# A change to a kernel

A Trainium2 kernel in raw Bass for eight cores. Each change is traced through the code before it is run; then its result is given, and at the end why.

## The inputs

From the reference program:

~~~python
kernel_name = 'mk_conv_seq_d4_conv_nchw512_r2_236206'
~~~

The reference program's inputs, by name, type and shape, before any split over the cores:

~~~text
x: float32 [8, 256, 32, 32]
L0_conv_gn_w: float32 [256]
L0_conv_gn_b: float32 [256]
L0_conv_wq: float32 [256, 256]
L0_conv_bq: float32 [256]
L0_conv_wk: float32 [256, 256]
L0_conv_bk: float32 [256]
L0_conv_wv: float32 [256, 256]
L0_conv_bv: float32 [256]
L0_conv_wp: float32 [256, 256]
L0_conv_bp: float32 [256]
L1_conv_gn_gamma: float32 [256]
L1_conv_gn_beta: float32 [256]
L1_conv_wq: float32 [256, 256]
L1_conv_bq: float32 [256]
L1_conv_wk: float32 [256, 256]
L1_conv_bk: float32 [256]
L1_conv_wv: float32 [256, 256]
L1_conv_bv: float32 [256]
L1_conv_wp: float32 [256, 256]
L1_conv_bp: float32 [256]
L2_conv_Wq: float32 [32, 256]
L2_conv_bq: float32 [32]
L2_conv_Wk: float32 [32, 256]
L2_conv_bk: float32 [32]
L2_conv_Wv: float32 [256, 256]
L2_conv_bv: float32 [256]
L2_conv_gamma: float32 [1]
L3_conv_w_proj: float32 [256, 768]
L3_conv_b_proj: float32 [768]
L3_conv_w_out: float32 [256, 256]
L3_conv_b_out: float32 [256]
~~~

## The kernel

This version passes the check below. Parts that the changes do not touch are left out, as marked.

~~~python
from contextlib import ExitStack
import concourse.bass as bass
from concourse import mybir
F32 = mybir.dt.float32
F32R = mybir.dt.float32r
ALU = mybir.AluOpType
ACT = mybir.ActivationFunctionType
AX_X = mybir.AxisListType.X
CORES = 8
P = 128
C = 256
CT = C // P
N = 1024
NT = N // P
CH = 512
NCH = N // CH
TCH = CH // P
GROUPS = 32
GN_EPS = 1e-6
D = 32
H = 8
HG = P // D
NG = H // HG
ST = 3 * D
SCALE_C = float(C) ** -0.5
SCALE_D = float(D) ** -0.5
DMA = 16
VW = C + 2
BLK = NG * NCH
# ... lines 30 to 33 left out
SINGLES = NCH * PAIRS
# ... lines 35 to 37 left out
PV_BANK, DEN_BANK, MAX_BANK = 3, 4, 5
# ... lines 39 to 48 left out
SMALL = {}
for _l in range(2):
    for _name in ("gn_w", "gn_b", "bq", "bk", "bv", "bp"):
        SMALL[_l, _name] = (len(SMALL) * CT, CT)
_at = len(SMALL) * CT
for _key, _width in (((2, "bv"), CT), ((2, "gamma"), 1), ((2, "bq"), 1), ((2, "bk"), 1), ((3, "b"), 3 * NG), ((3, "b_out"), CT)):
# ... lines 55 to 57 left out
def build(nc, x, consts, small_dram, w_gn, w2, w3, out):
    ctx = ExitStack()
    with ctx:
        def sb(name, shape, dt=F32):
            return ctx.enter_context(nc.sbuf_tensor(name, shape, dt))
        def sem(name):
            return ctx.enter_context(nc.semaphore(name))
        def sems(name, n):
            return [sem(f"{name}{i}") for i in range(n)]
        banks = ctx.enter_context(nc.psum_tensor("banks", [P, 8, CH], F32))
        xa = sb("xa", [P, CT, N])
# ... lines 69 to 72 left out
        PB = 3
        probs = sb("probs", [P, PB, N])
        turned = sb("turned", [P, NCH, 2, NT, CH], F32R)
        q2, k2 = u_hi[0:ST, 0, :], u_hi[0:ST, 1, :]
        raw = sb("raw", [P, 2, 4, CT, C])
        u_w = [sb(f"u_w_{s}", [P, CT, C], F32R) for s in ("hi", "lo")]
        v_w = [sb(f"v_w_{s}", [P, CT, VW], F32R) for s in ("hi", "lo")]
# ... lines 80 to 88 left out
        out_w = sb("out_w", [P, CT, C])
        small = sb("small", [P, NS])
        ident_mean = sb("ident_mean", [P, 2, P])
        ident, gmean = ident_mean[:, 0, :], ident_mean[:, 1, :]
        ones = sb("ones", [P, D])
        bq_wide = sb("bq_wide", [P, 2, CT, P])
        u_b = sb("u_b", [P, 2, CT])
        o_b = sb("o_b", [P, 3, CT])
        t_b = sb("t_b", [P, 2])
        out_b = sb("out_b", [P, CT])
        def col(l, name):
            at, width = SMALL[l, name]
            return small[:, at:at + width]
        stats = sb("stats", [P, CT, NCH, 6])
        mv = sb("mv", [P, CT, 2])
        gm, dm, vv, ve = (sb(n, [P, CT]) for n in ("gm", "dm", "vv", "ve"))
# ... lines 105 to 107 left out
        rstd, gn_s, gn_t = (sb(n, [P, CT]) for n in ("rstd", "gn_s", "gn_t"))
        t_row, row_max, full_max, bias, den, rden = (sb(n, [P, NT]) for n in ("t_row", "row_max", "full_max", "bias", "den", "rden"))
        stacks = [[turned[:, g, 1 - part].rearrange("p (c h) n -> p c h n", c=NCH) for part in range(2)] for g in range(NG)]
        split_at = [a[:, t, :] for a in (u_hi, u_lo) for t in range(CT)]
        split_at += [v.rearrange("p (a j) c -> p a (j c)", a=2)[:, a, :] for v in (v_hi, v_lo) for a in range(2)]
        qk3 = [[(split_at[4 * g + 2 * part], split_at[4 * g + 2 * part + 1]) for part in range(2)] for g in range(NG)]
        v3 = raw[:, 0].rearrange("p a t c -> p (a t c)").rearrange("p (j c) -> p j c", j=NT)
        heads = raw[:, 1].rearrange("p a t c -> p (a t c)").rearrange("p (g n) -> p g n", g=NG)
        probs3 = [h.rearrange("p t n -> p (t n)"), probs[:, 0:2, :].rearrange("p b n -> p (b n)"), raw23[:, 0:HG * CH],
                  sb("probs3a", [P, HG * CH]), sb("probs3b", [P, HG * CH])]
        probs3 = [b.rearrange("p (h n) -> p h n", h=HG) for b in probs3]
        heads_raw = probs[:, 2, 0:CH]
        rden3 = sb("rden3", [P, CH])
        rden_turned = sb("rden_turned", [P, CH // D])
# ... lines 122 to 133 stand in the diff
        stats_made = sem("stats_made")
        mv_made, gmean_made, gvar_in, gvar_made, ve_made, rstd_made, norm_made = (
            sems(n, 2) for n in ("mv_made", "gmean_made", "gvar_in", "gvar_made", "ve_made", "rstd_made", "norm_made"))
        h_made = sems("h_made", 2)
        hi_done, lo_done = sems("hi_done", 4), sems("lo_done", 4)
        u_made, u_hi_done, u_lo_done = sems("u_made", 3), sems("u_hi_done", 3), sems("u_lo_done", 3)
        v_made, v_hi_done, v_lo_done, t_made = sems("v_made", 3), sems("v_hi_done", 3), sems("v_lo_done", 3), sems("t_made", 2)
        s_made, bias_set, exp_done, rden_done, p_done = (sems(n, 3) for n in ("s_made", "bias_set", "exp_done", "rden_done", "p_done"))
        turn_made, turned_hi, turned_lo = sems("turn_made", 3), sems("turned_hi", 3), sems("turned_lo", 3)
        acc_made, x_new = sems("acc_made", 3), sems("x_new", 3)
        unit_made, unit_hi, unit_full, unit_lo = sem("unit_made"), sem("unit_hi"), sem("unit_full"), sem("unit_lo")
        stacked, pool_stacked, ones_placed = sems("stacked", len(STACKS)), sem("pool_stacked"), sem("ones_placed")
        first_made, first_done = sem("first_made"), sem("first_done")
        max3_made, max3_done, head_max_made, rows_made, rows_done = (sem(n) for n in ("max3_made", "max3_done", "head_max_made", "rows_made", "rows_done"))
        rows_placed = sems("rows_placed", BLK)
        ring3_full, ring3_free, pv3_made, pv3_copied = sem("ring3_full"), sem("ring3_free"), sem("pv3_made"), sem("pv3_copied")
        sum3_done, sum3_used, den3_made = sem("sum3_done"), sem("sum3_used"), sem("den3_made")
        inverted, heads_div, proj_made, out_done, stored = (sem(n) for n in ("inverted", "heads_div", "proj_made", "out_done", "stored"))
        def tile(t):
            return slice(t * P, (t + 1) * P)
        def chunk(ch):
            return slice(ch * CH, (ch + 1) * CH)
        def pair(first):
            return banks[:, first:first + 2, :].rearrange("p a n -> p (a n)")
        def value_banks(j2):
            return 4 + 2 * (j2 % 2)
        def turned_half(part, it, half):
            return turned[:, it // TCH, part, half * TCH:(half + 1) * TCH, tile(it % TCH)]
        def turn_bank(half):
            return banks[:, 4 + half, :].rearrange("p (j n) -> p j n", n=P)
# ... lines 164 to 169 stand in the diff
        BESIDE = 2
        LATE = 1
        FIRST_BANK = 2
        START3 = [("unit", 2), ("unit", 3), ("unit", 4), ("unit", 5), ("first", 0), ("unit", 6), ("first", 1), ("unit", 7), ("first", 2),
                  ("unit", 8), ("first", 3), ("unit", 9), ("unit", 10)]
        def unit_bank(n):
            return banks[:, UNIT_BANKS[n % len(UNIT_BANKS)], :]
        def qk_before(n):
# ... lines 178 to 180 left out
        def stack_of(kind, g, ch):
            n = [k == kind and of == g and ch in chunks for k, of, chunks in STACKS].index(True)
            return stacked[n], 3 * DMA * (HG - POOL_HEADS if n == POOL_STACK else HG)
# ... lines 184 to 214 left out
        def stack(eng, n, of_group, done):
            kind, g, chunks = STACKS[n]
            part = "qk".index(kind)
            lo_row, at = (2, 1)[part], slice(chunks[0] * CH, (chunks[-1] + 1) * CH)
            eng.wait_ge(unit_lo, qk_before(unit_index(kind, g, chunks[-1]) + 1))
            for hd in of_group:
                for r in range(3):
                    src = qk3[g][part][r == lo_row][D * hd:D * (hd + 1), at]
                    dst = stacks[g][part][D * r:D * (r + 1), chunks[0]:chunks[-1] + 1, hd, :]
                    src = src.rearrange("p (c n) -> p c n", n=CH)
                    eng.dma_start(dst.bitcast(F32), src.bitcast(F32)).then_inc(done, DMA)
# ... lines 226 to 235 stand in the diff
            sp.dma_start(raw2, w2).then_inc(w2_loaded, DMA)
            sp.dma_start(raw3, w3[:, 0:3]).then_inc(w3_loaded, DMA)
            sp.dma_start(out_w[:, :, :], w3[:, 3]).then_inc(out_w_loaded, DMA)
            def place_rows(n):
                sp.wait_ge(*rows_copied(n))
                dst = stacks[n // NCH][0][ST:ST + 1, n % NCH, :, :].rearrange("p h (t q) -> p (h t) q", q=P)
                sp.dma_start(dst.bitcast(F32), max_rows[n % 2].bitcast(F32)).then_inc(rows_placed[n], DMA)
            for n in range(POOL_STACK):
                stack(sp, n, range(HG), stacked[n])
            stack(sp, POOL_STACK, range(POOL_HEADS, HG), stacked[POOL_STACK])
            place_rows(0)
            for n in range(POOL_STACK + 1, len(STACKS)):
                stack(sp, n, range(HG), stacked[n])
            for n in range(1, BLK):
                place_rows(n)
            for ch in range(NCH):
                for t in range(CT):
                    sp.wait_ge(out_done, CT * ch + t + 1)
                    sp.dma_start(out[:, t, chunk(ch)], xa[:, t, chunk(ch)]).then_inc(stored, DMA)
            sp.wait_ge(stored, DMA * NCH * CT)
        @block.tensor
        def _(pe):
            mm = nc.tensor.matmul
            def mm3(dst, lhs, rhs, first, last):
                for n, (i, j) in enumerate(((0, 0), (0, 1), (1, 0))):
                    ins = mm(dst, lhs[i], rhs[j], start=first and n == 0, stop=last and n == 2)
                return ins
            def halves(both, *at):
                return [b[at] for b in both]
            full = slice(0, P)
            h_both, u_both, v_both = (h_hi, h_lo), (u_hi, u_lo), (v_hi, v_lo)
            def make_u_weights(l):
                pe.wait_ge(wqk_loaded[l], DMA)
                if l:
                    pe.wait_ge(exp_done[l - 1], NT)
                for t in range(CT):
                    for m in range(CT):
                        ins = mm(banks[:, 0, t * C:(t + 1) * C], raw[:, l, 0, m, tile(t)], raw[:, l, 1, m, :], start=m == 0, stop=m == CT - 1)
                ins.then_inc(uw_made[l], 1)
            def make_v_weights(l, t):
                if t == 0:
                    pe.wait_ge(wvp_loaded[l], DMA)
                for m in range(CT):
                    mm(banks[:, VW_BANK + t, 0:C], raw[:, l, 2, m, tile(t)], raw[:, l, 3, m, :], start=m == 0, stop=m == CT - 1)
# ... lines 280 to 304 stand in the diff
            def group_variance(l):
                pe.wait_ge(gvar_in[l], 1)
                mm(banks[:, 6, 2 * CT:3 * CT], gmean, vv[:, :], start=True, stop=True).then_inc(gvar_made[l], 1)
            def convolve_u(l, k):
                which, ch = k % 2, k // 2
                if k == 0:
                    if l < 2:
                        pe.wait_ge(uw_lo_done[l], 1)
# ... lines 313 to 320 stand in the diff
                        for i in range(2):
                            mm(banks[:, k, :], u_w[i][:, t, tile(which)], h_hi[:, t, chunk(ch)], start=t == 0 and i == 0, stop=False)
                    for t in range(CT):
                        pe.wait_ge(lo_done[l], CT * ch + t + 1)
                        ins = mm(banks[:, k, :], u_w[0][:, t, tile(which)], h_lo[:, t, chunk(ch)], start=False, stop=t == CT - 1)
                else:
                    for t in range(CT):
                        pe.wait_ge(lo_done[l], CT * ch + t + 1)
                        ins = mm3(banks[0:ST, k, :], halves(qk_w2, full, which, t), halves(h_both, full, t, chunk(ch)), t == 0, t == CT - 1)
                ins.then_inc(u_made[l], 1)
            def convolve_values(l, j2):
                if j2 == 0 and l == 2:
                    pe.wait_ge(w2_lo, 2)
                if j2 == 0 and l < 2:
# ... lines 335 to 340 stand in the diff
                for e in range(2):
                    for t in range(CT):
                        ins = mm3(banks[:, value_banks(j2) + e, 0:width], halves(h_both, full, t, tile(2 * j2 + e)), halves(w, full, t),
                                  t == 0, t == CT - 1)
                ins.then_inc(v_made[l], 1)
            def scores(l, it):
                if it < 2:
                    pe.wait_ge(u_lo_done[l], 4)
                else:
                    pe.wait_ge(exp_done[l], it - 1)
                for half in range(NCH):
                    dst = banks[:, 2 * (it % 2) + half, :]
                    if l == 2:
                        ins = mm(dst, q2[:, tile(it)], k2[:, chunk(half)], start=True, stop=True)
                    else:
                        for t in range(CT):
                            ins = mm3(dst, halves(u_both, full, t, tile(it)), halves(h_both, full, t, chunk(half)), t == 0, t == CT - 1)
                ins.then_inc(s_made[l], 1)
            def turn(l, it):
                pe.wait_ge(p_done[l], it + 1)
                for half in range(NCH):
# ... lines 362 to 365 left out
                    for j in range(TCH):
                        ins = nc.tensor.transpose(turn_bank(half)[:, j, :], probs[:, it % PB, tile(half * TCH + j)], ident)
                    ins.then_inc(turn_made[l], 1)
            def weigh(l, ch, mt, keys):
                if keys[0] == 0:
                    if mt == 0:
                        pe.wait_ge(turned_lo[l], halves_turned(TCH * (ch + 1) - 1, NCH - 1))
                    if ch == 0:
                        pe.wait_ge(v_lo_done[l], NT // 2)
                    else:
                        pe.wait_ge(x_new[l], mt + 1)
                for jt in keys:
                    ins = mm3(banks[:, 6 + mt, :], halves(v_both, full, jt, tile(mt)), [turned[:, ch, part, jt, :] for part in range(2)],
                              jt == 0, jt == NT - 1)
                if keys[-1] == NT - 1:
                    ins.then_inc(acc_made[l], 1)
            def attend(l):
                all_keys, early, late = range(NT), range(NT // 2), range(NT // 2, NT)
                if l < 2:
                    for k in range(4):
# ... lines 386 to 391 stand in the diff
                    convolve_u(l, 0)
                    convolve_u(l, 1)
                    convolve_values(l, 0)
                    convolve_values(l, 1)
                    convolve_u(l, 2)
                    convolve_u(l, 3)
                scores(l, 0)
# ... lines 399 to 406 left out
                    weigh(l, 0, 0, all_keys)
                    turn(l, NT - 2)
                else:
                    weigh(l, 0, 0, early)
                    turn(l, NT - 3)
                    weigh(l, 0, 0, late)
                    turn(l, NT - 2)
# ... lines 414 to 436 stand in the diff
                kind, g, at = UNITS[n]
                dst = unit_bank(n)
                pe.wait_ge(lo_done[3], CT * ((at if kind != "v" else at // 2) + 1))
                if n == 0:
                    pe.wait_ge(w3_lo, 3)
                if BESIDE <= n < 2 * BESIDE:
                    pe.wait_ge(x_new[2], CT + 1 + n - BESIDE)
# ... lines 444 to 448 left out
                if kind == "v":
                    for e in range(2):
                        for t in range(CT):
                            ins = mm3(dst[:, e * C:(e + 1) * C], halves(h_both, full, t, tile(2 * at + e)), halves(w_qkv3, full, 2, t), t == 0, t == CT - 1)
                else:
                    for t in range(CT):
                        ins = mm3(dst, halves(w_qkv3, full, "qk".index(kind), t, tile(g)), halves(h_both, full, t, chunk(at)), t == 0, t == CT - 1)
                ins.then_inc(unit_made, 1)
            def first_maxima(half, t):
                pe.wait_ge(unit_hi, 1 + unit_index("k", 0, half))
                if half or t:
                    pe.wait_ge(first_done, NCH * (half * TCH + t))
                for hd in range(HG):
                    rows = slice(D * hd, D * (hd + 1))
                    ins = mm(banks[:, FIRST_BANK + hd, :], qk3[0][0][0][rows, tile(t)], qk3[0][1][0][rows, chunk(half)], start=True, stop=True)
                    if hd % 2:
                        ins.then_inc(first_made, 1)
            def row_max3(c):
                n, m = 1 + c // SINGLES, c % SINGLES
                hd, t, half = m // (NCH * TCH), m // NCH % TCH, m % NCH
                g, ch = n // NCH, n % NCH
                if m == 0:
                    pe.wait_ge(*stack_of("q", g, ch))
                    pe.wait_ge(pool_stacked, 3 * POOL_HEADS * DMA)
                    for key_chunk in range(NCH):
                        pe.wait_ge(*stack_of("k", g, key_chunk))
                if c == 0:
                    pe.wait_ge(first_done, 2 * NCH * TCH)
# ... lines 477 to 480 left out
                mm(max_bank(c), stacks[g][0][0:ST, ch, hd, tile(t)], stacks[g][1][0:ST, half, hd, :], start=True, stop=True).then_inc(max3_made, 1)
            def turn_max3(n):
# ... lines 483 to 485 left out
                mm(row_bank(n), head_max[:, n, :], ident, start=True, stop=True).then_inc(rows_turned(n)[0], 1)
            def score3(s, hd):
                n = s // NT
                g, ch, jt = n // NCH, n % NCH, s % NT
                if jt == 0 and hd == 0:
                    if n == 0:
                        pe.wait_ge(unit_full, qk_before(len(UNITS)))
                        pe.wait_ge(unit_hi, len(UNITS))
                        pe.wait_ge(first_done, 2 * NCH * TCH)
                        pe.wait_ge(*stack_of("q", 0, 0))
                        for key_chunk in range(NCH):
                            pe.wait_ge(*stack_of("k", 0, key_chunk))
                    pe.wait_ge(ones_placed, g + 1)
                    pe.wait_ge(rows_placed[n], DMA)
                use, dst = ring("score", s, hd)
# ... lines 501 to 505 left out
                mm(dst, stacks[g][1][0:ST + 1, jt // TCH, hd, tile(jt % TCH)], stacks[g][0][0:ST + 1, ch, hd, :], start=True, stop=True).then_inc(ring3_full, 1)
            def weigh3(s):
# ... lines 508 to 513 left out
                for hd in range(HG):
                    ins = mm(banks[D * hd:D * (hd + 1), PV_BANK, :], v3[:, jt, (n // NCH * HG + hd) * D:(n // NCH * HG + hd + 1) * D],
                             probs3[s % PB3][:, hd, :], start=jt == 0, stop=jt == NT - 1)
                ins.then_inc(pv3_made, 1)
            def add_denominators(s, first, last):
                for hd in range(HG):
                    ins = mm(banks[D * hd:D * (hd + 1), DEN_BANK, :], ones[:, :], probs3[s % PB3][:, hd, :], start=first, stop=last)
                return ins
            def denominators(k):
                n, at = k // (NT // 2), k % (NT // 2)
                pe.wait_ge(sum3_done, k + 1)
                if at == 0 and n:
                    pe.wait_ge(inverted, (DIVIDE_PARTS - 1) * (n - 1) + 1)
                ins = add_denominators(2 * k, at == 0, at == NT // 2 - 1)
                ins.then_inc(sum3_used, 1)
            def project(ch, t, groups):
                pe.wait_ge(heads_div, groups[-1] * NCH + ch + 1)
# ... lines 531 to 534 left out
                for group in groups:
                    ins = mm(proj_bank(t), out_w[:, group, tile(t)], heads[:, group, chunk(ch)], start=group == 0, stop=group == NG - 1)
                if groups[-1] == NG - 1:
                    ins.then_inc(proj_made, 1)
# ... lines 539 to 559 left out
            for s in range(STEPS3):
# ... lines 561 to 574 left out
                if n == BLK - 1 and jt == PROJ_AT:
                    for t in range(CT):
                        project(0, t, range(NG))
            for t in range(CT):
                project(1, t, range(1))
            denominators(STEPS3 // 2 - 2)
            add_denominators(STEPS3 - 2, False, False)
            pe.wait_ge(ring3_free, ring("score", STEPS3 - 1, HG - 1)[0] + 1)
            add_denominators(STEPS3 - 1, False, True).then_inc(den3_made, 1)
            weigh3(STEPS3 - 1)
            for t in range(CT):
                project(1, t, range(1, NG))
# ... lines 587 to 592 stand in the diff
                act.wait_ge(uw_made[l], 1)
                run(u_w[0].rearrange("p t c -> p (t c)"), banks[:, 0, :], ACT.Copy).then_inc(uw_hi_done[l], 1)
            def split_v_weights(l):
                act.wait_ge(vw_made[l], CT)
                run(v_w[0][:, :, :], banks[:, VW_BANK:VW_BANK + CT, 0:VW], ACT.Copy).then_inc(vw_hi_done[l], 1)
            def normalise(l, ch):
                act.wait_ge(norm_made[l], 1)
                for t in range(CT):
                    run(h_hi[:, t, chunk(ch)], xa[:, t, chunk(ch)], ACT.Identity, bias=gn_t[:, t:t + 1], scale=gn_s[:, t:t + 1]).then_inc(hi_done[l], 1)
            def split_input(l, ch, tiles=range(CT)):
                for t in tiles:
                    act.wait_ge(x_new[l - 1], CT * ch + t + 1)
                    run(h_hi[:, t, chunk(ch)], xa[:, t, chunk(ch)], ACT.Copy).then_inc(hi_done[l], 1)
            def split_u(l, k):
                which, ch = k % 2, k // 2
# ... lines 608 to 614 stand in the diff
            def split_values(l, j2):
                act.wait_ge(v_made[l], j2 + 1)
                first = value_banks(j2)
                run(v_hi[:, 2 * j2:2 * j2 + 2, :], banks[:, first:first + 2, 0:C], ACT.Copy).then_inc(v_hi_done[l], 1)
            def exps(l, it):
                act.wait_ge(bias_set[l], it + 1)
                if it >= PB:
                    act.wait_ge(turn_made[l], halves_turned(it - PB, NCH - 1))
                run(probs[:, it % PB, :], pair(2 * (it % 2)), ACT.Exp, bias=bias[:, it:it + 1], scale=SCALE_C if l < 2 else 1.0,
                    accum_out=den[:, it:it + 1]).then_inc(exp_done[l], 1)
            def split_turned(l, it):
                for half in range(NCH):
                    act.wait_ge(turn_made[l], halves_turned(it, half))
                    run(turned_half(0, it, half), turn_bank(half), ACT.Copy).then_inc(turned_hi[l], 1)
            def attend(l):
# ... lines 630 to 649 left out
                for it in range(2, NT):
                    if it > 2:
                        if it >= LAG[l]:
                            split_turned(l, it - LAG[l])
                        exps(l, it)
                    else:
                        exps(l, it)
                        if it >= LAG[l]:
# ... lines 658 to 672 stand in the diff
            split_input(2, 0)
            act.wait_ge(w3_loaded, DMA)
            for part in range(3):
                run(w_qkv3[0][:, part], raw3[:, part], ACT.Copy).then_inc(w3_hi, 1)
            split_input(2, 1)
            attend(2)
            split_input(3, 0)
            def unit_high(n):
                kind, g, at = UNITS[n]
                act.wait_ge(unit_made, n + 1)
                if kind == "v":
                    run(v3[:, 2 * at:2 * at + 2, :].rearrange("p t c -> p (t c)"), unit_bank(n), ACT.Copy).then_inc(unit_hi, 1)
                else:
                    part = "qk".index(kind)
                    run(qk3[g][part][0][:, chunk(at)], unit_bank(n), ACT.Identity, bias=col(3, "b")[:, part * NG + g:part * NG + g + 1]).then_inc(unit_hi, 1)
            def unit_entire(n):
                kind, g, at = UNITS[n]
# ... lines 690 to 694 left out
                run(unit_whole(k), unit_bank(n), ACT.Identity, bias=col(3, "b")[:, part * NG + g:part * NG + g + 1]).then_inc(unit_full, 1)
            def copy_rows(n):
                act.wait_ge(*rows_turned(n))
                if n >= 2:
                    act.wait_ge(rows_placed[n - 2], DMA)
                run(max_rows[n % 2], row_bank(n), ACT.Copy, scale=-1.0).then_inc(rows_copied(n)[0], 1)
            def exp3(s):
# ... lines 702 to 710 left out
                for hd in range(HG):
                    use, src = ring("score", s, hd)
                    act.wait_ge(ring3_full, use + 1)
                    run(probs3[s % PB3][:, hd, :], src, ACT.Exp, scale=SCALE_D).then_inc(ring3_free, 1)
# ... lines 715 to 739 left out
        def _(pool):
            tt = nc.gpsimd.tensor_tensor
            pool.wait_ge(set_for_pool, 1)
            pool.wait_ge(small_loaded, DMA)
            for l in range(2):
                tt(bq_wide[:, l, :, :], ones[:, 0:1].unsqueeze(2).to_broadcast([P, CT, P]), col(l, "bq").unsqueeze(2).to_broadcast([P, CT, P]),
                   ALU.mult).then_inc(bq_wide_set, 1)
            def attend(l):
                for it in range(NT):
                    pool.wait_ge(exp_done[l], it + 1)
                    tt(rden[:, it:it + 1], den[:, it:it + 1], neg_one[:, :], ALU.pow).then_inc(rden_done[l], 1)
                    pool.wait_ge(rden_done[l], it + 1)
                    tt(probs[:, it % PB, :], probs[:, it % PB, :], rden[:, it:it + 1].to_broadcast([P, N]), ALU.mult).then_inc(p_done[l], 1)
            for l in range(3):
                if l < 2:
                    pool.wait_ge(ve_made[l], 1)
                    tt(rstd[:, :], ve[:, :], neg_half[:, :], ALU.pow).then_inc(rstd_made[l], 1)
                if l == 0:
                    pool.wait_ge(w2_loaded, DMA)
                    tt(gamma_wv, raw_v2, col(2, "gamma").to_broadcast([P, CT * C]), ALU.mult).then_inc(gamma_done, 1)
# ... lines 760 to 764 left out
            def unit_low(n):
                kind, g, at = UNITS[n]
# ... lines 767 to 770 left out
                tt(lo[:, chunk(at)], unit_whole(qk_before(n)), hi[:, chunk(at)].bitcast(F32), ALU.subtract).then_inc(unit_lo, 1)
# ... lines 772 to 775 left out
            tt(h_lo[:, 0, chunk(1)], xa[:, 0, chunk(1)], h_hi[:, 0, chunk(1)].bitcast(F32), ALU.subtract).then_inc(lo_done[3], 1)
# ... lines 777 to 781 left out
            for g in range(1, NG):
                place_ones(g)
            def sum_pair(k):
# ... lines 785 to 787 left out
                tt(both, both, other, ALU.add).then_inc(sum3_done, 1)
            def divide_heads(n):
                pool.wait_ge(inverted, (DIVIDE_PARTS - 1) * (n + 1))
                pool.wait_ge(pv3_copied, n + 1)
                tt(heads[:, n // NCH, chunk(n % NCH)], heads_raw, rden3[:, :], ALU.mult).then_inc(heads_div, 1)
# ... lines 793 to 797 left out
        def _(dve):
            tt, ts, stt = nc.vector.tensor_tensor, nc.vector.tensor_scalar, nc.vector.scalar_tensor_tensor
            links = [0]
            def link(ins):
                links[0] += 1
                ins.then_inc(chain, 1)
                dve.wait_ge(chain, links[0])
            nc.vector.memset(neg_half[:, :], -0.5)
            nc.vector.memset(neg_one[:, :], -1.0)
            nc.vector.memset(ones[:, :], 1.0).then_inc(set_for_pool, 1)
            link(nc.vector.memset(neg_scale[:, :], -SCALE_C))
            def statistics(ch, tiles=range(CT)):
                for t in tiles:
                    nc.vector.bn_stats(stats[:, t, ch, :], xa[:, t, chunk(ch)]).then_inc(stats_made, 1)
            def normalise(l):
                dve.wait_ge(stats_made, (l + 1) * CT * NCH)
# ... lines 814 to 833 stand in the diff
                    dve.wait_ge(hi_done[l], part)
                    tt(h_lo[:, t, chunk(ch)], h[:, t, chunk(ch)], h_hi[:, t, chunk(ch)].bitcast(F32), ALU.subtract).then_inc(lo_done[l], 1)
            def split_input(l, ch, tiles=range(CT)):
                for t in tiles:
                    dve.wait_ge(hi_done[l], ch * CT + t + 1)
                    tt(h_lo[:, t, chunk(ch)], xa[:, t, chunk(ch)], h_hi[:, t, chunk(ch)].bitcast(F32), ALU.subtract).then_inc(lo_done[l], 1)
            def split_u_weights(l):
                dve.wait_ge(uw_hi_done[l], 1)
                tt(u_w[1].rearrange("p t c -> p (t c)"), banks[:, 0, :], u_w[0].rearrange("p t c -> p (t c)").bitcast(F32), ALU.subtract).then_inc(uw_lo_done[l], 1)
# ... lines 843 to 855 stand in the diff
                if l < 2:
                    stt(out=u_lo[:, which, chunk(ch)], in0=banks[:, k, :], scalar=u_b[:, l, which:which + 1],
                        in1=u_hi[:, which, chunk(ch)].bitcast(F32), op0=ALU.add, op1=ALU.subtract).then_inc(u_lo_done[l], 1)
                else:
                    rows = (slice(2 * D, 3 * D), slice(D, 2 * D))[which]
                    low = u_hi[rows, which, chunk(ch)]
                    stt(out=low, in0=banks[rows, k, :], scalar=col(2, ("bq", "bk")[which])[rows, :], in1=low.bitcast(F32),
                        op0=ALU.add, op1=ALU.subtract).then_inc(u_lo_done[l], 1)
            def split_values(l, j2):
                first = value_banks(j2)
                dve.wait_ge(v_hi_done[l], j2 + 1)
                if l < 2:
                    ts(t_row[:, 2 * j2:2 * j2 + 2].unsqueeze(2), banks[:, first:first + 2, C:C + 1], t_b[:, l:l + 1], None, ALU.add).then_inc(t_made[l], 1)
                tt(v_lo[:, 2 * j2:2 * j2 + 2, :], banks[:, first:first + 2, 0:C], v_hi[:, 2 * j2:2 * j2 + 2, :].bitcast(F32), ALU.subtract).then_inc(v_lo_done[l], 1)
            def row_maximum(l, it):
                at = slice(it, it + 1)
                dve.wait_ge(s_made[l], it + 1)
                link(nc.vector.tensor_reduce(row_max[:, at], pair(2 * (it % 2)), AX_X, ALU.max))
                if l < 2:
                    dve.wait_ge(t_made[l], it // 2 + 1)
                    link(tt(full_max[:, at], row_max[:, at], t_row[:, at], ALU.add))
                    stt(out=bias[:, at], in0=full_max[:, at], scalar=t_row[:, at], in1=neg_scale[:, :], op0=ALU.subtract, op1=ALU.mult).then_inc(bias_set[l], 1)
                else:
                    ts(bias[:, at], row_max[:, at], -1.0, None, ALU.mult).then_inc(bias_set[l], 1)
            def split_turned(l, it):
                for half in range(NCH):
                    dve.wait_ge(turned_hi[l], halves_turned(it, half))
                    tt(turned_half(1, it, half), turn_bank(half), turned_half(0, it, half).bitcast(F32), ALU.subtract).then_inc(turned_lo[l], 1)
            def finish(l, ch, mt):
                dve.wait_ge(acc_made[l], ch * CT + mt + 1)
                stt(out=xa[:, mt, chunk(ch)], in0=banks[:, 6 + mt, :], scalar=o_b[:, l, mt:mt + 1], in1=xa[:, mt, chunk(ch)],
                    op0=ALU.add, op1=ALU.add).then_inc(x_new[l], 1)
            def attend(l):
                if l < 2:
                    if l:
                        split_v_weights(l)
                    for k in range(4):
# ... lines 893 to 898 stand in the diff
                    split_u(l, 0)
                    split_u(l, 1)
                    split_values(l, 0)
                    split_values(l, 1)
                    split_u(l, 2)
                    split_u(l, 3)
                row_maximum(l, 0)
# ... lines 906 to 911 left out
                    if l == 2 and it == 2:
                        split_values(l, 3)
                    if it >= LAG[l]:
                        split_turned(l, it - LAG[l])
                if l == 2:
                    split_turned(l, NT - 3)
                finish(l, 0, 0)
# ... lines 919 to 938 stand in the diff
            dve.wait_ge(w2_hi, 2)
            tt(v_w2[1].rearrange("p t c -> p (t c)"), gamma_wv, v_w2[0].rearrange("p t c -> p (t c)").bitcast(F32), ALU.subtract).then_inc(w2_lo, 1)
            for t in range(CT):
                finish(0, 1, t)
                dve.wait_ge(x_new[0], CT + t + 1)
# ... lines 944 to 950 stand in the diff
                dve.wait_ge(w3_hi, part + 1)
                tt(w_qkv3[1][:, part], raw3[:, part], w_qkv3[0][:, part].bitcast(F32), ALU.subtract).then_inc(w3_lo, 1)
            finish(1, 1, 0)
            finish(1, 1, 1)
            split_input(2, 1)
            dve.wait_ge(ob2_done, 1)
            attend(2)
            split_input(3, 0)
            def row_max3(c):
                n, m = 1 + c // SINGLES, c % SINGLES
                dve.wait_ge(max3_made, c + 1)
                nc.vector.tensor_reduce(half_max[:, n % 2, m // NCH, m % NCH:m % NCH + 1], max_bank(c), AX_X, ALU.max).then_inc(max3_done, 1)
# ... lines 963 to 967 left out
            def first_maxima(half, t):
                of_heads = half_max[:, 0, :, half].rearrange("p (h t) -> p h t", h=HG)
                for at in range(0, HG, 2):
                    dve.wait_ge(first_made, NCH * (half * TCH + t) + at // 2 + 1)
                    nc.vector.tensor_reduce(of_heads[:, at:at + 2, t], banks[:, FIRST_BANK + at:FIRST_BANK + at + 2, :], AX_X, ALU.max).then_inc(first_done, 1)
# ... lines 973 to 987 left out
            def divide_last():
# ... lines 989 to 991 left out
                tt(heads[:, n // NCH, chunk(n % NCH)], banks[:, PV_BANK, :], rden3[:, :], ALU.mult).then_inc(heads_div, 1)
            def add_projection(ch, t):
                dve.wait_ge(proj_made, ch * CT + t + 1)
                stt(out=xa[:, t, chunk(ch)], in0=proj_bank(t), scalar=out_b[:, t:t + 1], in1=xa[:, t, chunk(ch)],
                    op0=ALU.add, op1=ALU.add).then_inc(out_done, 1)
# ... lines 997 to 1006 left out
            dve.wait_ge(first_done, 2 * NCH * TCH)
# ... lines 1008 to 1026 left out
def kernel(**inputs):
# ... lines 1028 to 1039 left out
    group_mean = np.kron(np.eye(P // per), np.full((per, per), 1.0 / per)).astype(np.float32)
    arrays["consts"] = np.stack([np.eye(P, dtype=np.float32), group_mean], axis=1)
    small = []
    for l, (gn_w, gn_b) in enumerate((("gn_w", "gn_b"), ("gn_gamma", "gn_beta"))):
        small += [columns(inputs[f"L{l}_conv_{name}"]) for name in (gn_w, gn_b, "bq", "bk", "bv", "bp")]
# ... lines 1045 to 1047 left out
    small += [np.tile(inputs[f"L2_conv_{name}"], P // D).reshape(P, 1) for name in ("bq", "bk")]
    b_heads = inputs["L3_conv_b_proj"].reshape(NG, HG, 3, D)
    small.append(b_heads.transpose(1, 3, 2, 0).reshape(P, 3 * NG))
# ... lines 1051 to 1065 left out
~~~

## The check

Each version is built for the chip and then run in the instruction-level simulator with its race detector on. The run must end, and the outputs must be finite and agree with the reference within bounds. A version can fail by a data race, a semaphore race, a deadlock, NaN or inf, wrong values, a read of memory that it has not written, or a refusal by the build. The simulator fills memory that was never written with NaN and refuses most reads of bytes that still belong to an earlier tile. The race detector takes semaphore waits and drains, with what follows from them, as order. Queue order serves between TensorE's matmuls and transposes, except in the row-tile case below; on another engine it does not order a compute instruction's write after an earlier compute instruction's read, whatever the distance. It also counts as data races, when nothing orders them, two engines on one PSUM bank and 32-partition quadrant, reads included; two matmuls from different row tiles of one tiling mode into one bank and quadrant; and two Pool instructions in which different Q7 cores both read or both write the same 16 partitions, the cores being counted from each operand's start partition. A wait on an engine's compute instruction covers its earlier compute instructions. Most reads of SBUF or PSUM bytes last written under another tensor's name are refused, padding included.

## Change 1, to the kernel above

~~~diff
--- before.py
+++ after.py
@@ -122,12 +122,12 @@
         half_max = sb("half_max", [P, 2, PAIRS, NCH])
         head_max = sb("head_max", [P, BLK, PAIRS])
         max_rows = [w.rearrange("p t c -> p (t c)")[0:PAIRS, 0:P] for w in u_w]
-        consts_loaded, small_loaded, x_loaded = sem("consts_loaded"), sem("small_loaded"), sems("x_loaded", NCH)
+        consts_loaded, small_loaded, x_loaded = sem("consts_loaded"), sem("small_loaded"), sems("x_loaded", CT)
         wqk_loaded, wvp_loaded, w2_loaded, w3_loaded, out_w_loaded = sems("wqk_loaded", 2), sems("wvp_loaded", 2), sem("w2_loaded"), sem("w3_loaded"), sem("out_w_loaded")
         ones_set, set_for_pool, bq_wide_set = sem("ones_set"), sem("set_for_pool"), sem("bq_wide_set")
-        uw_made, vw_made, bias_made = sems("uw_made", 2), sems("vw_made", 2), sems("bias_made", 2)
+        uw_made, vw_made, u_bias_made, o_bias_made = (sems(n, 2) for n in ("uw_made", "vw_made", "u_bias_made", "o_bias_made"))
         uw_hi_done, uw_lo_done, vw_hi_done, vw_lo_done = (sems(n, 2) for n in ("uw_hi_done", "uw_lo_done", "vw_hi_done", "vw_lo_done"))
-        bias_done = sems("bias_done", 2)
+        u_bias_done, o_bias_done = sems("u_bias_done", 2), sems("o_bias_done", 2)
         gamma_done, ob2_done = sem("gamma_done"), sem("ob2_done")
         w2_hi, w2_lo, w3_hi, w3_lo = sem("w2_hi"), sem("w2_lo"), sem("w3_hi"), sem("w3_lo")
         chain = sem("chain")
@@ -164,6 +164,7 @@
         def halves_turned(it, half):
             return NCH * it + half + 1
         VW_BANK = 4
+        BIAS_BANK, BIAS = 6, 8
         UNITS = [("q", 0, 0), ("k", 0, 0), ("v", 0, 0), ("v", 0, 1), ("k", 0, 1), ("q", 0, 1),
                  ("q", 1, 0), ("k", 1, 0), ("v", 0, 2), ("v", 0, 3), ("k", 1, 1), ("q", 1, 1)]
         UNIT_BANKS = (0, 1, 6, 7)
@@ -226,10 +227,8 @@
         block = ctx.enter_context(nc.Block())
         @block.sync
         def _(sp):
-            for ch in range(NCH):
-                for t in range(CT):
-                    sp.dma_start(xa[:, t, chunk(ch)], x[:, t, chunk(ch)]).then_inc(x_loaded[ch], DMA)
             sp.dma_start(raw[:, 0, 0:2], w_gn[0][:, 0:2]).then_inc(wqk_loaded[0], DMA)
+            sp.dma_start(xa[:, 1, :], x[:, 1, :]).then_inc(x_loaded[1], DMA)
             sp.dma_start(raw[:, 0, 2:4], w_gn[0][:, 2:4]).then_inc(wvp_loaded[0], DMA)
             sp.dma_start(raw[:, 1, 0:2], w_gn[1][:, 0:2]).then_inc(wqk_loaded[1], DMA)
             sp.dma_start(raw[:, 1, 2:4], w_gn[1][:, 2:4]).then_inc(wvp_loaded[1], DMA)
@@ -280,25 +279,29 @@
                 for m in range(CT):
                     ins = mm(banks[:, VW_BANK + t, C:VW], raw[:, l, 0, m, tile(t)], col(l, "bk")[:, m:m + 1].to_broadcast([P, VW - C]), start=m == 0, stop=m == CT - 1)
                 ins.then_inc(vw_made[l], 1)
-            def make_biases(l):
+            def make_u_bias(l):
                 pe.wait_ge(bq_wide_set, l + 1)
-                pe.wait_ge(wvp_loaded[l], DMA)
-                dst = banks[:, 3, :]
+                if l:
+                    pe.wait_ge(x_new[l - 1], CT + 1)
                 for t in range(CT):
                     for m in range(CT):
-                        mm(dst[:, t:t + 1], raw[:, l, 1, m, tile(t)], col(l, "bq")[:, m:m + 1], start=m == 0, stop=m == CT - 1)
+                        mm(banks[:, BIAS_BANK, BIAS + t:BIAS + t + 1], raw[:, l, 1, m, tile(t)], col(l, "bq")[:, m:m + 1], start=m == 0, stop=m == CT - 1)
+                for m in range(CT):
+                    ins = mm(banks[:, BIAS_BANK, BIAS + CT:BIAS + CT + 1], bq_wide[:, l, m, :], col(l, "bk")[:, m:m + 1], start=m == 0, stop=m == CT - 1)
+                ins.then_inc(u_bias_made[l], 1)
+            def make_o_bias(l):
+                pe.wait_ge(wvp_loaded[l], DMA)
+                at = BIAS + CT + 1
                 for t in range(CT):
                     for m in range(CT):
-                        mm(dst[:, CT + t:CT + t + 1], raw[:, l, 3, m, tile(t)], col(l, "bv")[:, m:m + 1], start=m == 0, stop=m == CT - 1)
-                for m in range(CT):
-                    ins = mm(dst[:, 2 * CT:2 * CT + 1], bq_wide[:, l, m, :], col(l, "bk")[:, m:m + 1], start=m == 0, stop=m == CT - 1)
+                        ins = mm(banks[:, BIAS_BANK, at + t:at + t + 1], raw[:, l, 3, m, tile(t)], col(l, "bv")[:, m:m + 1], start=m == 0, stop=m == CT - 1)
                 if l == 1:
                     pe.wait_ge(out_w_loaded, DMA)
                     for t in range(CT):
                         for g in range(NG):
-                            ins = mm(dst[:, 2 * CT + 1 + t:2 * CT + 2 + t], out_w[:, g, tile(t)], col(3, "b")[:, 2 * NG + g:2 * NG + g + 1],
+                            ins = mm(banks[:, BIAS_BANK, at + CT + t:at + CT + t + 1], out_w[:, g, tile(t)], col(3, "b")[:, 2 * NG + g:2 * NG + g + 1],
                                      start=g == 0, stop=g == NG - 1)
-                ins.then_inc(bias_made[l], 1)
+                ins.then_inc(o_bias_made[l], 1)
             def group_mean(l):
                 pe.wait_ge(mv_made[l], CT)
                 mm(banks[:, 6, 0:CT], gmean, mv[:, :, 0], start=True, stop=True).then_inc(gmean_made[l], 1)
@@ -313,8 +316,6 @@
                     else:
                         pe.wait_ge(w2_lo, 2)
                         pe.wait_ge(exp_done[l - 1], NT)
-                if k == 3 and l < 2:
-                    pe.wait_ge(bias_done[l], 1)
                 if l < 2:
                     for t in range(CT):
                         pe.wait_ge(hi_done[l], CT * ch + t + 1)
@@ -335,6 +336,9 @@
                     pe.wait_ge(vw_lo_done[l], 1)
                 if j2 == 1 and l:
                     pe.wait_ge(x_new[l - 1], CT * NCH)
+                if j2 == 1 and l < 2:
+                    pe.wait_ge(u_bias_done[l], 1)
+                    pe.wait_ge(o_bias_done[l], 1)
                 if j2 >= 2:
                     pe.wait_ge(v_lo_done[l], j2 - 1)
                 w, width = (v_w, VW) if l < 2 else (v_w2, C)
@@ -386,6 +390,8 @@
                         convolve_u(l, k)
                         if l == 0 and k < CT:
                             make_v_weights(0, k)
+                        if l == 0 and k == CT:
+                            make_o_bias(0)
                     convolve_values(l, 0)
                     convolve_values(l, 1)
                 else:
@@ -414,23 +420,23 @@
                 weigh(l, 0, 1, early)
                 turn(l, NT - 1)
                 weigh(l, 0, 1, late)
-                if l == 0:
-                    make_u_weights(1)
-                    make_biases(1)
                 if l < 2:
                     weigh(l, 1, 0, all_keys)
                     weigh(l, 1, 1, all_keys)
+            make_u_weights(0)
             pe.wait_ge(consts_loaded, DMA)
             pe.wait_ge(small_loaded, DMA)
             group_mean(0)
             group_variance(0)
-            make_u_weights(0)
-            make_biases(0)
+            make_u_bias(0)
             attend(0)
+            make_u_weights(1)
+            make_u_bias(1)
+            group_mean(1)
             make_v_weights(1, 0)
-            group_mean(1)
             group_variance(1)
             make_v_weights(1, 1)
+            make_o_bias(1)
             attend(1)
             attend(2)
             def convolve3(n):
@@ -587,6 +593,7 @@
         @block.scalar
         def _(act):
             run = nc.scalar.activation
+            act.dma_start(xa[:, 0, :], x[:, 0, :]).then_inc(x_loaded[0], DMA)
             act.dma_start(ident_mean[:, :, :], consts).then_inc(consts_loaded, DMA)
             act.dma_start(small[:, :], small_dram).then_inc(small_loaded, DMA)
             def split_u_weights(l):
@@ -608,7 +615,7 @@
                 act.wait_ge(u_made[l], k + 1)
                 if l < 2:
                     if k == 0:
-                        act.wait_ge(bias_done[l], 1)
+                        act.wait_ge(u_bias_done[l], 1)
                     run(u_hi[:, which, chunk(ch)], banks[:, k, :], ACT.Identity, bias=u_b[:, l, which:which + 1]).then_inc(u_hi_done[l], 1)
                 else:
                     run((q2, k2)[which][:, chunk(ch)], banks[0:ST, k, :], ACT.Identity, bias=col(2, ("bq", "bk")[which])[0:ST, :]).then_inc(u_hi_done[l], 1)
@@ -658,15 +665,15 @@
                             split_turned(l, it - LAG[l])
                 for it in range(NT - LAG[l], NT):
                     split_turned(l, it)
+            split_u_weights(0)
             normalise(0, 0)
-            split_u_weights(0)
             normalise(0, 1)
             attend(0)
-            split_u_weights(1)
             act.wait_ge(w2_loaded, DMA)
             run(qk_w2[0].rearrange("p a t c -> p (a t c)"), raw_qk2, ACT.Copy).then_inc(w2_hi, 1)
             act.wait_ge(gamma_done, 1)
             run(v_w2[0].rearrange("p t c -> p (t c)"), gamma_wv, ACT.Copy).then_inc(w2_hi, 1)
+            split_u_weights(1)
             normalise(1, 0)
             normalise(1, 1)
             attend(1)
@@ -814,20 +821,26 @@
                 for t in range(CT):
                     nc.vector.bn_aggr(mv[:, t, :], stats[:, t, :, :].rearrange("p a s -> p (a s)")).then_inc(mv_made[l], 1)
                 dve.wait_ge(gmean_made[l], 1)
-                nc.vector.tensor_copy(gm[:, :], banks[:, 6, 0:CT])
                 link(tt(dm[:, :], mv[:, :, 0], banks[:, 6, 0:CT], ALU.subtract))
                 link(tt(dm[:, :], dm[:, :], dm[:, :], ALU.mult))
                 tt(vv[:, :], dm[:, :], mv[:, :, 1], ALU.add).then_inc(gvar_in[l], 1)
+                nc.vector.tensor_copy(gm[:, :], banks[:, 6, 0:CT])
                 dve.wait_ge(gvar_made[l], 1)
                 ts(ve[:, :], banks[:, 6, 2 * CT:3 * CT], GN_EPS, None, ALU.add).then_inc(ve_made[l], 1)
+                if l:
+                    split_u_weights(l)
                 dve.wait_ge(rstd_made[l], 1)
                 link(tt(gn_s[:, :], rstd[:, :], col(l, "gn_w"), ALU.mult))
-                link(tt(gn_t[:, :], gm[:, :], gn_s[:, :], ALU.mult))
-                tt(gn_t[:, :], col(l, "gn_b"), gn_t[:, :], ALU.subtract).then_inc(norm_made[l], 1)
+                for t in range(CT):
+                    ins = stt(out=gn_t[:, t:t + 1], in0=gm[:, t:t + 1], scalar=gn_s[:, t:t + 1], in1=col(l, "gn_b")[:, t:t + 1],
+                              op0=ALU.mult, op1=ALU.subtract, reverse1=True)
+                ins.then_inc(norm_made[l], 1)
                 dve.wait_ge(norm_made[l], 1)
             def split_normalised(l, ch):
                 for t in range(CT):
                     ts(h[:, t, chunk(ch)], xa[:, t, chunk(ch)], gn_s[:, t:t + 1], gn_t[:, t:t + 1], ALU.mult, ALU.add).then_inc(h_made[l], 1)
+                if l == 0 and ch == 0:
+                    split_u_weights(0)
                 for t in range(CT):
                     part = ch * CT + t + 1
                     dve.wait_ge(h_made[l], part)
@@ -843,13 +856,16 @@
             def split_v_weights(l):
                 dve.wait_ge(vw_hi_done[l], 1)
                 tt(v_w[1][:, :, :], banks[:, VW_BANK:VW_BANK + CT, 0:VW], v_w[0][:, :, :].bitcast(F32), ALU.subtract).then_inc(vw_lo_done[l], 1)
-            def keep_biases(l):
-                dve.wait_ge(bias_made[l], 1)
-                nc.vector.tensor_copy(u_b[:, l, :], banks[:, 3, 0:CT])
-                tt(o_b[:, l, :], banks[:, 3, CT:2 * CT], col(l, "bp"), ALU.add)
+            def keep_u_bias(l):
+                dve.wait_ge(u_bias_made[l], 1)
+                nc.vector.tensor_copy(u_b[:, l, :], banks[:, BIAS_BANK, BIAS:BIAS + CT])
+                nc.vector.tensor_copy(t_b[:, l:l + 1], banks[:, BIAS_BANK, BIAS + CT:BIAS + CT + 1]).then_inc(u_bias_done[l], 1)
+            def keep_o_bias(l):
+                at = BIAS + CT + 1
+                dve.wait_ge(o_bias_made[l], 1)
                 if l == 1:
-                    tt(out_b[:, :], banks[:, 3, 2 * CT + 1:3 * CT + 1], col(3, "b_out"), ALU.add)
-                nc.vector.tensor_copy(t_b[:, l:l + 1], banks[:, 3, 2 * CT:2 * CT + 1]).then_inc(bias_done[l], 1)
+                    tt(out_b[:, :], banks[:, BIAS_BANK, at + CT:at + 2 * CT], col(3, "b_out"), ALU.add)
+                tt(o_b[:, l, :], banks[:, BIAS_BANK, at:at + CT], col(l, "bp"), ALU.add).then_inc(o_bias_done[l], 1)
             def split_u(l, k):
                 which, ch = k % 2, k // 2
                 dve.wait_ge(u_hi_done[l], k + 1)
@@ -893,6 +909,8 @@
                         split_u(l, k)
                         if l == 0 and k == 1:
                             split_v_weights(l)
+                        if l == 0 and k == CT:
+                            keep_o_bias(0)
                     split_values(l, 0)
                     split_values(l, 1)
                 else:
@@ -919,20 +937,18 @@
                 split_turned(l, NT - 2)
                 split_turned(l, NT - 1)
                 finish(l, 0, 1)
-            for ch in range(NCH):
-                dve.wait_ge(x_loaded[ch], DMA * CT)
-                statistics(ch)
+            for t in range(CT):
+                dve.wait_ge(x_loaded[t], DMA)
+                for ch in range(NCH):
+                    statistics(ch, [t])
             dve.wait_ge(small_loaded, DMA)
             normalise(0)
             split_normalised(0, 0)
-            split_u_weights(0)
-            keep_biases(0)
+            keep_u_bias(0)
             split_normalised(0, 1)
             attend(0)
             dve.wait_ge(x_new[0], CT)
             statistics(0)
-            split_u_weights(1)
-            keep_biases(1)
             ts(o_b[:, 2, :], col(2, "bv"), col(2, "gamma"), None, ALU.mult).then_inc(ob2_done, 1)
             dve.wait_ge(w2_hi, 1)
             tt(qk_w2[1].rearrange("p a t c -> p (a t c)"), raw_qk2, qk_w2[0].rearrange("p a t c -> p (a t c)").bitcast(F32), ALU.subtract).then_inc(w2_lo, 1)
@@ -944,7 +960,9 @@
                 statistics(1, [t])
             normalise(1)
             split_normalised(1, 0)
+            keep_u_bias(1)
             split_normalised(1, 1)
+            keep_o_bias(1)
             attend(1)
             split_input(2, 0)
             for part in range(3):
~~~

### Trace

1. The hunks, in order.
 - Semaphores: `x_loaded` is sized CT; `bias_made`/`bias_done` become `u_bias_made`, `o_bias_made`, `u_bias_done`, `o_bias_done`.
 - Constants: `BIAS_BANK, BIAS = 6, 8`.
 - Sync: `wqk_loaded[0]` DMA first, then `xa[:, 1, :]`. The `xa[:, 0, :]` DMA moves to the scalar queue.
 - PE: `make_biases` (bank 3) splits into `make_u_bias` and `make_o_bias`, both on bank 6.
 - `convolve_u` loses its `bias_done` wait at k == 3; `convolve_values` at j2 == 1 gains waits on both new done semaphores.
 - `attend` runs `make_o_bias(0)` after k == 2; the layer-1 weights leave `attend`. The top-level PE order changes.
 - ACT: `split_u` waits on `u_bias_done`; `split_u_weights` moves for both layers.
 - DVE `normalise`: the copy to `gm` moves below the `gvar_in` increment, `split_u_weights(1)` goes inside, and `gn_t` is made by two `stt`.
 - DVE: `keep_u_bias`, `keep_o_bias` and statistics by tile t.

2. Input loads. `x_loaded[0]` gets 16 from the ACT DMA and `x_loaded[1]` gets 16 from the SP DMA. The DVE waits `x_loaded[t], DMA` for each t, then runs two `bn_stats`, so `stats_made` reaches 4 = `(0 + 1) * CT * NCH`. ACT's later reads of `xa` follow `norm_made[0]`, which follows both loads. Each semaphore has one DMA, so no mixed count can meet the wait. This closes.

3. Columns of bank 6. Mean uses 0:2, variance 4:6, u bias 8:10, the scalar bias 10:11, o bias 11:13, out bias 13:15. All lie within 512 fp32 and are disjoint. Does a `start=True` destroy a neighbour? The Trainium skill's PSUM page says the first matmul clears only the bits and keeps the data. Every two-matmul group here finishes before the next starts, so the values hold.

4. Mean and variance in layer 0, by hand. PE: `group_mean(0)` waits `mv_made[0] >= 2`, writes bank 6 columns 0:2, and `gmean_made[0]` becomes 1. DVE then issues:
 - `link(tt(dm..., banks[:, 6, 0:CT], ALU.subtract))`, read of bank 6, waited for;
 - `link(tt(dm, dm, dm, mult))`;
 - `tt(vv...).then_inc(gvar_in[l], 1)`, `gvar_in[0]` = 1;
 - `nc.vector.tensor_copy(gm[:, :], banks[:, 6, 0:CT])`, a read of bank 6 after that increment.
 PE: `pe.wait_ge(gvar_in[l], 1)`, then `mm(banks[:, 6, 2 * CT:3 * CT], gmean, vv...)`, a write into bank 6, all four quadrants.
 Does anything hold the matmul until the copy has ended? The wait covers the `vv` instruction and those before it, not the copy behind it. The copy carries no increment, and the DVE's next wait, `gvar_made`, orders only what follows it. Before the change the copy stood ahead of two `link` waits and was covered by `gvar_in`. Now the DVE read and the PE write of one bank and quadrant are unordered, though their columns are disjoint. The PSUM page says that semaphores must guard by bank and quadrant, not by address.

5. The same pair in layer 1. Between `group_mean(1)` and `group_variance(1)` stands `make_v_weights(1, 0)`, whose waits are on `wvp_loaded[1]` alone. It comes before the `gvar_in[1]` wait and supplies no order with the copy either. The pair is open again.

6. `make_u_bias(0)` comes straight after `group_variance(0)`. Its only wait at l == 0 is `pe.wait_ge(bq_wide_set, 1)`, set by Pool from constants. It then writes bank 6 columns 8:11. Meanwhile the DVE, after `gvar_made[0]`, runs `ts(ve[:, :], banks[:, 6, 2 * CT:3 * CT], ...)`, a read of bank 6. Is `ve_made` waited for by PE before these matmuls? No line does so. This is a second unordered pair, which the old bank 3 avoided.

7. `make_o_bias(1)` waits `wvp_loaded[1]` and `out_w_loaded`, both DMAs. It writes bank 6 while the DVE may run `ts(ve...)` or `keep_u_bias(1)`, which reads columns 8:11. `make_v_weights(1, 1)` adds no wait on the DVE. This pair is open as well.

8. `make_o_bias(0)` after `convolve_u(0, 2)`. That convolution waits `lo_done[0]` up to 4, whose increments come from `split_normalised(0, 1)`, after `keep_u_bias(0)` on the DVE. A wait covers the earlier DVE instructions, so the reads of bank 6 have ended. `convolve_values(0, 1)` writes banks 6 and 7 after `o_bias_done[0] >= 1`. Both close.

9. `make_u_bias(1)` waits `x_new[0] >= 3`, so `finish(0, 1, 0)` has read bank 6. `make_u_weights(1)` waits `exp_done[0] >= 8` before it writes bank 0. Closed.

10. Deadlock. In `normalise(1)` the DVE waits `uw_hi_done[1]` from ACT. ACT needs `w2_loaded`, `gamma_done` and `uw_made[1]`, none of which depends on that DVE wait. For layer 0, ACT waits `uw_made[0]`, which PE makes from `wqk_loaded[0]` alone. In `split_normalised(0, 0)` the DVE therefore gets `uw_hi_done[0]`. `u_bias_made[0]` precedes `attend(0)` on PE. No cycle appears.

11. Values and same-engine hazards. `stt` with `op0=mult`, `op1=subtract, reverse1=True` gives `gn_b - gm*gn_s`, as before. `gm` is covered by the `link` on `gn_s`, since a wait covers earlier DVE instructions. `t_b` and `u_b` reach their readers through `u_bias_done`, then ACT's `u_hi_done`. `o_b` reaches `finish` through `o_bias_done` and `acc_made`. All operands are legal for their engines.

12. Forecast. No hang, illegal operand or wrong formula shows. The first fault met is the `gm` copy of bank 6 against `group_variance(0)`, unordered on every schedule. The `ve` read against `make_u_bias(0)` follows at once. A detector that counts two engines on one bank and quadrant should report a data race.

Verdict before the run: it fails with a data race (chance of passing: 3 in 100).

### Result

The version failed with a data race.

~~~text
PsumBankConflict: PSUM bank conflict (core 0): PE WRITE(banks) and the earlier DVE READ(banks) both use PSUM bank 6, partitions 0-31, and nothing orders them: the earlier instruction is DVE instruction #14 and engine PE is only synchronized with DVE instructions through #13.
Prior Instruction I-3055 : DVE TensorCopy out=[dt.float32@gm_set:[[2, 128], [1, 2]]] in=[dt.float32@banks_set+3072:[[4096, 128], [1, 2]]] 
Current Instruction I-161 :  PE Matmult wait:S[gvar_in0]>=1 out=[dt.float32@banks_set+3076:[[4096, 128], [1, 2]]] in=[dt.float32@vv_set:[[2, 128], [1, 2]], dt.float32@ident_mean_set+128:[[256, 128], [1, 128]]] start_tensor_calc=True stop_tensor_calc=True tile_size=(128, 128) tile_position=(0, 0)  update:S[gvar_made0]++1
~~~

## Trying a fix

Step 4 found this: DVE #14 is the `gm` copy, the PE matmul waits `gvar_in0`, covering DVE only through #13. The copy must precede that increment. Steps 6 and 7 name the same slip at `make_u_bias(0)` and `make_o_bias(1)`; they need `ve_made[0]` and `u_bias_done[1]`.

~~~diff
--- before.py
+++ after.py
@@ -284,4 +284,6 @@
                 if l:
                     pe.wait_ge(x_new[l - 1], CT + 1)
+                else:
+                    pe.wait_ge(ve_made[l], 1)
                 for t in range(CT):
                     for m in range(CT):
@@ -292,4 +294,5 @@
             def make_o_bias(l):
                 pe.wait_ge(wvp_loaded[l], DMA)
+                pe.wait_ge(u_bias_done[l], 1)
                 at = BIAS + CT + 1
                 for t in range(CT):
@@ -824,6 +827,6 @@
                 link(tt(dm[:, :], mv[:, :, 0], banks[:, 6, 0:CT], ALU.subtract))
                 link(tt(dm[:, :], dm[:, :], dm[:, :], ALU.mult))
+                nc.vector.tensor_copy(gm[:, :], banks[:, 6, 0:CT])
                 tt(vv[:, :], dm[:, :], mv[:, :, 1], ALU.add).then_inc(gvar_in[l], 1)
-                nc.vector.tensor_copy(gm[:, :], banks[:, 6, 0:CT])
                 dve.wait_ge(gvar_made[l], 1)
                 ts(ve[:, :], banks[:, 6, 2 * CT:3 * CT], GN_EPS, None, ALU.add).then_inc(ve_made[l], 1)
~~~

`gvar_in` now covers the copy, `ve_made[0]` the `ve` read, and `u_bias_done[1]` both that read and `keep_u_bias(1)` in layer 1. None of these increments needs a later PE instruction, since `uw_made[1]` and `u_bias_made[1]` are already given, so no cycle forms. The remaining risk is in left-out lines: ACT's `qk_w2` split no longer follows `uw_made[1]`, and an alias there could show a hidden race. Chance of passing: 85 in 100.

The patched version passed the check.

The run confirms that the patched version, not run on a chip, has none of the pairs of steps 4 to 7 left; no run tested a hunk alone. The patch cures the fault by real order. It gives up the later `gm` copy and the overlap of the bias matmuls with the DVE's reads. The wait on `u_bias_done[0]` repeats order that step 8 found; `keep_u_bias(1)` could stand before `split_normalised(1, 0)`, so that PE waits for less.

## Why change 1 failed

Two engines on one PSUM bank and quadrant need order between them, whatever columns they use; the stated check and the PSUM page of the Trainium skill both guard that way. Before the change the copy stood ahead of both `link` calls and of the increment that releases PE, and the biases were made in bank 3, away from the statistics.

A run on a chip could go wrong too. The PSUM page measures that overlapping TensorE writes and VectorE reads on one bank and quadrant raise `PSUM_COLLISION`, and that the colliding reader mostly gets wrong data. Nothing prevents overlap here. Not run on a chip.

The trace in hindsight. The forecast was right, and by the real cause. Step 4 decided it, and it holds.

The result settles step 4's pair in layer 0. The run stopped there, so the pairs of steps 5 to 7 were not reported in the failing version; by the code they stand. The patched version has none of them: the moved copy closes step 5, `ve_made[0]` closes step 6 and `u_bias_done[1]` closes step 7. No run shows which of them the detector would have reported next.

Step 10 partly rests on left-out Pool lines; the passing run supports its finding, with the two added kinds of wait in place.

To carry over. When an access to a PSUM bank moves past the increment that releases another engine to use that bank, check whether any wait still covers the access, by bank and quadrant and not by column. When results are gathered into one bank, check each matmul there against the other engines' reads and writes of that bank.
